# A change to a kernel

A Trainium2 kernel in raw Bass. Each change is traced through the code before it is run; then its result is given, and at the end why.

## The inputs

From the reference program:

~~~python
kernel_name = 'mk_adj_resnorm_d4_adj_r2_8b119c'
~~~

The reference program's inputs, by name, type and shape:

~~~text
x: float32 [64, 128, 256]
adj: float32 [64, 128, 128]
L0_gnn_Wq_w: float32 [256, 256]
L0_gnn_Wq_b: float32 [256]
L0_gnn_Wk_w: float32 [256, 256]
L0_gnn_Wk_b: float32 [256]
L0_gnn_Wv_w: float32 [256, 256]
L0_gnn_Wv_b: float32 [256]
L1_gnn_W1: float32 [256, 256]
L1_gnn_b1: float32 [256]
L1_gnn_W2: float32 [256, 256]
L1_gnn_b2: float32 [256]
L1_gnn_W3: float32 [256, 256]
L1_gnn_b3: float32 [256]
L2_gnn_W1: float32 [512, 256]
L2_gnn_b1: float32 [512]
L2_gnn_gamma: float32 [512]
L2_gnn_beta: float32 [512]
L2_gnn_W2: float32 [256, 512]
L2_gnn_b2: float32 [256]
L3_gnn_Wq: float32 [256, 256]
L3_gnn_bq: float32 [256]
L3_gnn_Wk: float32 [256, 256]
L3_gnn_bk: float32 [256]
L3_gnn_Wv: float32 [256, 256]
L3_gnn_bv: float32 [256]
L3_gnn_Wo: float32 [256, 256]
L3_gnn_bo: float32 [256]
~~~

## The kernel

This version passes the check below. Parts that the changes do not touch are left out, as marked.

~~~python
from contextlib import ExitStack
# ... lines 2 to 7 stand in the diff
P = 128
D = 256
C = D // P
GB = 4
N4 = GB * P
HID = 512
HC = HID // P
HEADS = 8
DH = D // HEADS
JR = P // DH
EPS = 1e-5
# ... lines 19 to 48 stand in the diff
        ps4 = ps[:].rearrange("p k (b n) -> p k b n", b=GB)
        ps2 = ps[:].rearrange("p k (b n) -> p k b n", b=2)
        packed = sb("packed", [P, PACKED])
        w = {}
        at = 0
# ... lines 54 to 77 stand in the diff
        adjB = sb("adjB", [P, GB, P])
        hT = sb("hT", [P, GB, P]); cnt = sb("cnt", [P, 3, GB]); bhT = sb("bhT", [P, GB, P + 1])
        dn = sb("dn", [P, 5, GB]); gm = sb("gm", [P, GB, P]); gmT = sb("gmT", [P, GB, P]);
# ... lines 81 to 90 stand in the diff
        rstd = [sb(f"rstd{i}", [P, GB]) for i in range(4)]
        held = sb("held", [P, 1])
# ... lines 93 to 98 stand in the diff
        s0_done = sem("s0_done"); e0_ready = sem("e0_ready"); p0_ready = sem("p0_ready")
        p0T_done = sem("p0T_done"); p0T_ready = sem("p0T_ready"); att_done = sem("att_done")
        rs0_ready = sem("rs0_ready"); off0_ready = sem("off0_ready"); xb_ready = sem("xb_ready"); res0_ready = sem("res0_ready")
        norm_step = [sem(f"norm{i}_step") for i in range(4)]
        rstd_ready = [sem(f"rstd{i}_ready") for i in range(4)]
        x0_ready = sem("x0_ready"); ax_done = sem("ax_done"); ax_ready = sem("ax_ready")
        z1_done = sem("z1_done"); z1_ready = sem("z1_ready"); s2_done = sem("s2_done"); s2_ready = sem("s2_ready")
        z2_done = sem("z2_done"); z2_ready = sem("z2_ready"); s3_done = sem("s3_done"); s3_ready = sem("s3_ready")
        x0b_ready = sem("x0b_ready"); gcn_done = sem("gcn_done"); res1_ready = sem("res1_ready"); x1_ready = sem("x1_ready")
        inc_step = sem("inc_step"); inc_ready = sem("inc_ready"); gram_done = sem("gram_done")
        degree_step = sem("degree_step"); gm_ready = sem("gm_ready"); gmT_done = sem("gmT_done"); gmT_ready = sem("gmT_ready")
        gx_done = sem("gx_done"); gx_ready = sem("gx_ready"); up_done = sem("up_done"); up_ready = sem("up_ready")
        sq_ready = sem("sq_ready"); sqs_step = sem("sqs_step"); sqs_ready = sem("sqs_ready")
        down_done = sem("down_done"); var_step = sem("var_step"); h_rstd_ready = sem("h_rstd_ready"); y2_ready = sem("y2_ready")
        x1d_step = sem("x1d_step"); x1d_ready = sem("x1d_ready"); hyper_done = sem("hyper_done")
        res2_ready = sem("res2_ready"); x2_ready = sem("x2_ready"); x2T_done = sem("x2T_done"); x2T_ready = sem("x2T_ready")
        qk_done = sem("qk_done"); qk_ready = sem("qk_ready"); v3_done = sem("v3_done"); v3_ready = sem("v3_ready")
        s3h_done = sem("mha_scores_done"); masked_ready = sem("masked_ready"); mx_step = sem("mx_step")
        mx_ready = sem("mx_ready"); exp_ready = sem("exp_ready"); den_step = sem("den_step"); pr_ready = sem("pr_ready")
        prT_done = sem("prT_done"); prT_act = sem("prT_even_ready"); prT_dve = sem("prT_odd_ready")
        ctx_done = sem("ctx_done"); ctx_ready = sem("ctx_ready"); x2b_ready = sem("x2b_ready")
        wo_done = sem("wo_done"); res3_ready = sem("res3_ready"); x3_ready = sem("x3_ready")
        block = ctx.enter_context(nc.Block())
        def run(eng, steps, last_in_loop=NG - 1):
            def turn(t):
                for stage, name in SCHEDULE:
                    back = "ABC".index(stage)
                    if name in steps and not (isinstance(t, int) and not 0 <= t - back < NG):
                        steps[name](t - back)
            for t in range(3):
                turn(t)
            with eng.Fori(3, last_in_loop + 1) as t:
                turn(t)
            for t in range(last_in_loop + 1, NG + 2):
                turn(t)
# ... lines 134 to 140 stand in the diff
            return isinstance(g, int) and g == NG - 1
        @block.sync
        def _(sp):
            sp.dma_start(packed[:, 0:FIRST], A["weights"][:, 0:FIRST]).then_inc(setup_in, 16)
            sp.dma_start(rows[:], A["rows"].partition_broadcast(P)).then_inc(setup_in, 16)
            sp.dma_start(xT[:], A["xT"][0]).then_inc(xT_in, 16)
            sp.dma_start(adjA[:], A["adj"][0]).then_inc(adjA_in, 16)
            sp.dma_start(x[:], A["x"][0]).then_inc(x_in, 16)
            sp.dma_start(adjTA[:], A["adjT"][0]).then_inc(adjTA_in, 16)
            sp.dma_start(packed[:, FIRST:PACKED], A["weights"][:, FIRST:PACKED]).then_inc(weights_in, 16)
            sp.dma_start(adjB[:], A["adj"][0]).then_inc(adjB_in, 16)
            def next_xT(g):
                if not final(g):
                    sp.wait_ge(s0_done, g + 1)
                    sp.dma_start(xT[:], A["xT"][g + 1]).then_inc(xT_in, 16)
            def next_adjA(g):
                if not final(g):
                    sp.wait_ge(p0_ready, GB * g + GB)
                    sp.dma_start(adjA[:], A["adj"][g + 1]).then_inc(adjA_in, 16)
            def next_x(g):
                if not final(g):
                    sp.wait_ge(res0_ready, GB * g + GB)
                    sp.dma_start(x[:], A["x"][g + 1]).then_inc(x_in, 16)
            def next_adjTA(g):
                if not final(g):
                    sp.wait_ge(gcn_done, 2 * g + 2)
                    sp.wait_ge(inc_ready, g + 1)
                    sp.dma_start(adjTA[:], A["adjT"][g + 1]).then_inc(adjTA_in, 16)
            def next_adjB(g):
                if not final(g):
                    sp.wait_ge(masked_ready, GB * g + GB)
                    sp.dma_start(adjB[:], A["adj"][g + 1]).then_inc(adjB_in, 16)
# ... lines 173 to 185 stand in the diff
                    mm(ps[:, m, 0:D], wq0[:, o, m * P:(m + 1) * P], wk0[:, o, :], o, C)
                for o in range(C):
                    mm(ps[:, m, D:D + 1], wk0[:, o, m * P:(m + 1) * P], bq0[:, o, :], o, C)
# ... lines 189 to 198 left out
            pe.wait_ge(weights_in, 16)
            for o in range(C):
                last = mm(ps[:, 5, 0:D], rep[:, C + HC + o, :], w_o[:, o, :], o, C)
# ... lines 202 to 214 stand in the diff
                    if b < 2:
                        if not first(g):
# ... lines 217 to 225 stand in the diff
                    for c in range(C):
                        last = mm(ps4[:, 0, b], tT[:, c, b * P:(b + 1) * P], xT[:, c, b * P:(b + 1) * P], c, C)
                last.then_inc(s0_done, 1)
            def att_turn(g):
# ... lines 230 to 233 left out
            def att_out(g, pair):
                pe.wait_ge(p0T_ready, g + 1)
                for b in (2 * pair, 2 * pair + 1):
# ... lines 237 to 240 left out
                    else:
                        pe.wait_ge(res0_ready, GB * g + b - 1)
# ... lines 243 to 288 stand in the diff
                else:
                    pe.wait_ge(p0T_ready, g + 1)
                for b in (2 * pair, 2 * pair + 1):
                    last = mm(ps[:, pair, (b % 2) * (P + 1):(b % 2 + 1) * (P + 1)], hT[:, b, :], bhT[:, b, :])
                last.then_inc(gram_done, 1)
# ... lines 294 to 300 stand in the diff
                    pe.wait_ge(masked_ready, GB * g)
                for b in range(GB):
                    pe.wait_ge(x1_ready, GB * g + b + 1)
                    for c in range(C):
                        last = mm(ps4[:, 6 + c, b], x1[:, b, c * P:(c + 1) * P], gmT[:, b, :])
# ... lines 306 to 314 stand in the diff
                for b in (2 * half, 2 * half + 1):
                    if b == 3 and not first(g):
                        pe.wait_ge(res3_ready, 2 * g)
                    for f in range(HC):
                        mm(ps[:, 4 + b, 0:D + 1], upT[:, f, b * P:(b + 1) * P], w_down[:, f, :], f, HC)
                pe.wait_ge(sqs_ready, g + 1)
                for b in (2 * half, 2 * half + 1):
                    mm(ps[:, 4 + b, D + 1:D + 2], sqs[:, 0, b * P:(b + 1) * P], mean_mat[:, 0:1]).then_inc(down_done, 1)
            def hyper_out(g):
# ... lines 324 to 328 left out
            def mha_xt(g):
                for b in range(GB):
                    pe.wait_ge(x2_ready, GB * g + b + 1)
                    for c in range(C):
# ... lines 333 to 352 stand in the diff
                else:
                    pe.wait_ge(masked_ready, GB * g + 2)
# ... lines 355 to 360 left out
                last.then_inc(s3h_done, 1)
            def mha_turn(g, b):
# ... lines 363 to 369 stand in the diff
                last.then_inc(prT_done, 1)
            def mha_ctx(g, pair):
                pe.wait_ge(v3_ready, 2 * g + pair + 1)
                pe.wait_ge(prT_act, GB * g + 2 * pair + 2)
                pe.wait_ge(prT_dve, GB * g + 2 * pair + 2)
                for bb in range(2):
                    b = 2 * pair + bb
                    for i in range(C):
                        for j in range(JR):
                            h = JR * i + j
                            last = mm(ps4[j * DH:(j + 1) * DH, 4 + 2 * pair, 2 * i + bb], v3[:, b, h * DH:(h + 1) * DH],
                                      prT[:, bb, 2 * j + i, :])
                last.then_inc(ctx_done, 1)
# ... lines 383 to 387 left out
                last.then_inc(wo_done, 1)
            run(pe, {
# ... lines 390 to 396 stand in the diff
                "mha_scores0": lambda g: mha_scores(g, 0), "mha_scores1": lambda g: mha_scores(g, 1),
                "mha_turn0": lambda g: mha_turn(g, 0), "mha_turn1": lambda g: mha_turn(g, 1),
# ... lines 399 to 401 left out
        @block.scalar
        def _(act):
# ... lines 404 to 410 stand in the diff
                    act.copy(raw0[:, b:b + 1], ps[:, 2 + b % 2, D:D + 1])
                    act.copy(v0[:, b, 0:D], ps[:, 2 + b % 2, 0:D]).then_inc(v0_ready, 1)
                act.wait_ge(v0_ready, GB * g + GB)
                act.activation(off0[:], raw0[:], ACT.Identity, bias=c0[:]).then_inc(off0_ready, 1)
            def att_scores(g):
                act.wait_ge(s0_done, g + 1)
                act.wait_ge(off0_ready, g + 1)
                for b in range(GB):
                    act.activation(e0[:, b, :], ps4[:, 0, b], ACT.Exp, bias=off0[:, b:b + 1]).then_inc(e0_ready, 1)
            def att_turn(g):
                act.wait_ge(p0T_done, g + 1)
                act.copy(p0T[:], ps[:, 1, :]).then_inc(p0T_ready, 1)
            def mha_v(g, k):
                act.wait_ge(v3_done, 2 * g + k + 1)
                act.copy(v3[:, 2 * k:2 * k + 2, :], ps2[:, 2 + k]).then_inc(v3_ready, 1)
# ... lines 426 to 452 stand in the diff
                    act.copy(gxT[:, c, :], ps[:, 6 + c, :]).then_inc(gx_ready, 1)
            def hyper_up(g):
                for f in range(HC):
                    act.wait_ge(up_done, 4 * g + f + 1)
                    act.activation(upT[:, f, :], ps[:, 4 + f, :], ACT.Relu, bias=b_up[:, f, :]).then_inc(up_ready, 1)
            def squares(g):
# ... lines 459 to 463 left out
            def mha_xt(g):
                act.wait_ge(x2T_done, g + 1)
                for c in range(C):
                    act.copy(x2T[:, c, :], ps[:, 6 + c, :]).then_inc(x2T_ready, 1)
            def mha_qk(g):
                for m in range(2 * C):
                    act.wait_ge(qk_done, 4 * g + m + 1)
                    act.activation(qkT[:, m, :], ps[:, 4 + m, :], ACT.Identity, bias=b_qk[:, m, :]).then_inc(qk_ready, 1)
# ... lines 472 to 476 left out
            def mha_turn(g, b):
                act.wait_ge(prT_done, GB * g + b + 1)
                act.copy(prT[:, b % 2, 0:4, :], ps4[:, turn_bank(b)]).then_inc(prT_act, 1)
# ... lines 480 to 490 stand in the diff
                "mha_exp2": lambda g: mha_exp(g, 2), "mha_exp3": lambda g: mha_exp(g, 3),
                "mha_turn0": lambda g: mha_turn(g, 0), "mha_turn1": lambda g: mha_turn(g, 1),
                "mha_turn2": lambda g: mha_turn(g, 2), "mha_turn3": lambda g: mha_turn(g, 3),
                "mha_ctx0": lambda g: mha_ctx(g, 0), "mha_ctx1": lambda g: mha_ctx(g, 1)})
        @block.vector
        def _(dve):
            dve.memset(ones[:], 1.0)
            dve.memset(mean_mat[:], 1.0 / HID)
            dve.memset(v0[:, :, D:D + 1], 1.0).then_inc(ones_ready, 1)
# ... lines 500 to 506 left out
            for c in range(C):
                last = dve.tensor_scalar(rep[:, C + HC + c, :], ones[:], w["bv3"][:, c, :], None, ALU.mult)
# ... lines 509 to 517 stand in the diff
                last = dve.tensor_scalar(w_down[:, f, 0:D], w_down[:, f, 0:D], gam[:, f, :], None, ALU.mult)
            last.then_inc(scaled_ready, 1)
            dve.wait_ge(setup_mm, 2)
            dve.tensor_tensor(r_o, r_o, ps[:, 5, 0:D], ALU.add)
            for f in range(HC):
# ... lines 523 to 528 stand in the diff
                n = 2 * len(pairs)
                for b in range(bs.start, bs.stop):
# ... lines 531 to 536 left out
                dve.tensor_scalar(var[i][:, bs], mv[i][:, bs, 1], EPS, None, ALU.add).then_inc(norm_step[i], len(pairs))
            def scale(i, g, pairs, t, ready):
                dve.wait_ge(rstd_ready[i], 2 * g + pairs[-1] + 1)
                for b in range(2 * pairs[0], 2 * pairs[-1] + 2):
                    dve.tensor_scalar(t[:, b, :], t[:, b, :], mv[i][:, b, 0:1], rstd[i][:, b:b + 1], ALU.subtract,
                                      ALU.mult).then_inc(ready, 1)
            def x0_stats(g):
                dve.wait_ge(res0_ready, GB * g + GB)
                stats(0, g, (0, 1), x0)
            def x0_norm(g):
                scale(0, g, (0, 1), x0, x0_ready)
            def x1_stats(g):
                dve.wait_ge(res1_ready, 2 * g + 2)
                stats(1, g, (0, 1), x1)
            def x1_norm(g):
                scale(1, g, (0, 1), x1, x1_ready)
            def x2_stats(g):
                dve.wait_ge(res2_ready, 2 * g + 2)
                stats(2, g, (0, 1), x2)
            def x2_norm(g):
# ... lines 557 to 561 left out
            def att_scores(g):
# ... lines 563 to 566 left out
            def att_out(g, pair):
                dve.wait_ge(xb_ready, g + 1)
                for b in (2 * pair, 2 * pair + 1):
                    dve.wait_ge(att_done, GB * g + b + 1)
                    dve.reciprocal(rs0[:, b:b + 1], ps[:, 2 + b % 2, D:D + 1]).then_inc(rs0_ready, 1)
# ... lines 572 to 582 stand in the diff
                dve.wait_ge(adjTA_in, 16 * g + 16)
                dve.tensor_scalar(hT[:], adjTA[:], 0.0, None, ALU.not_equal).then_inc(inc_step, 1)
                dve.tensor_copy(bhT[:, :, P:P + 1], adjTA[:, :, 0:1])
                step(1)
                dve.tensor_reduce(cnt[:, 0, :], hT[:], AX.X, ALU.add).then_inc(inc_step, 1)
# ... lines 588 to 593 left out
            def gram_scale(g):
# ... lines 595 to 614 left out
            def hyper_down(g, half):
                def step(k):
                    dve.wait_ge(var_step, 8 * g + 4 * half + k)
                bs = slice(2 * half, 2 * half + 2)
                dve.wait_ge(down_done, GB * g + 2 * half + 2)
                for b in (2 * half, 2 * half + 1):
                    last = dve.tensor_copy(mom[:, b, :], ps[:, 4 + b, D:D + 2])
                last.then_inc(var_step, 1)
                step(1)
                dve.tensor_tensor(hv[:, 0, bs], mom[:, bs, 0], mom[:, bs, 0], ALU.mult).then_inc(var_step, 1)
                step(2)
                dve.tensor_tensor(hv[:, 1, bs], mom[:, bs, 1], hv[:, 0, bs], ALU.subtract).then_inc(var_step, 1)
                step(3)
                dve.tensor_scalar(hv[:, 2, bs], hv[:, 1, bs], 0.0, EPS, ALU.max, ALU.add).then_inc(var_step, 1)
                dve.wait_ge(h_rstd_ready, 2 * g + half + 1)
                for b in (2 * half, 2 * half + 1):
                    dve.scalar_tensor_tensor(out=y2[:, b, :], in0=ps[:, 4 + b, 0:D], scalar=hv[:, 3, b:b + 1],
                                             in1=r_down[:], op0=ALU.mult, op1=ALU.add).then_inc(y2_ready, 1)
            def hyper_out(g):
# ... lines 634 to 651 left out
            def mha_div(g, b):
                dve.wait_ge(exp_ready, HEADS * (GB * g + b + 1))
                dve.reciprocal(den[:, b, 1, :], den[:, b, 0, :]).then_inc(den_step, 1)
            def mha_turn(g, b):
                dve.wait_ge(prT_done, GB * g + b + 1)
                dve.tensor_copy(prT[:, b % 2, 4:8, :], ps4[:, turn_bank(b) + 1]).then_inc(prT_dve, 1)
            def mha_wo(g, pair):
# ... lines 659 to 662 left out
                bs = slice(2 * pair, 2 * pair + 2)
                dve.tensor_tensor(x3[:, bs, :], ps2[:, 5 + 2 * pair], x2[:, bs, :], ALU.add).then_inc(res3_ready, 1)
# ... lines 665 to 671 stand in the diff
                "x3_norm0": lambda g: x3_norm(g, 0), "x3_norm1": lambda g: x3_norm(g, 1),
                "mha_scores0": lambda g: mha_scores(g, 0), "mha_scores1": lambda g: mha_scores(g, 1),
# ... lines 674 to 681 left out
        def _(pool):
            pool.memset(neg_half[:], -0.5)
            pool.memset(ident[:], 0.0).then_inc(ident_ready, 1)
# ... lines 685 to 692 left out
            def att_t(g):
                pool.wait_ge(x_in, 16 * g + 16)
                pool.tensor_tensor(x[:], x[:], r_v0[:].unsqueeze(1).broadcast_to([P, GB, D]), ALU.add).then_inc(xb_ready, 1)
            def x0_stats(g):
                inv_sqrt(0, g, (0, 1))
            def x1_stats(g):
                inv_sqrt(1, g, (0, 1))
            def x2_stats(g):
                inv_sqrt(2, g, (0, 1))
            def x0_bias(g):
                pool.wait_ge(ax_done, g + 1)
                pool.tensor_tensor(x0[:], x0[:], r_g3[:].unsqueeze(1).broadcast_to([P, GB, D]), ALU.add).then_inc(x0b_ready, 1)
            def x1_twice(g):
                pool.wait_ge(gx_done, g + 1)
                pool.tensor_tensor(x1[:], x1[:], x1[:], ALU.add).then_inc(x1d_step, 1)
                pool.wait_ge(x1d_step, g + 1)
                pool.tensor_tensor(x1[:], x1[:], r_b2[:].unsqueeze(1).broadcast_to([P, GB, D]), ALU.add).then_inc(x1d_ready, 1)
            def squares(g):
                pool.wait_ge(sq_ready, 4 * g + 2)
                pool.tensor_tensor(sqs[:, 1, :], sq[:, 0, :], sq[:, 1, :], ALU.add).then_inc(sqs_step, 1)
                pool.wait_ge(sqs_step, 2 * g + 1)
                pool.wait_ge(sq_ready, 4 * g + 3)
                pool.tensor_tensor(sqs[:, 0, :], sqs[:, 1, :], sq[:, 2, :], ALU.add).then_inc(sqs_step, 1)
                pool.wait_ge(sqs_step, 2 * g + 2)
                pool.wait_ge(sq_ready, 4 * g + 4)
                pool.tensor_tensor(sqs[:, 0, :], sqs[:, 0, :], sq[:, 3, :], ALU.add).then_inc(sqs_ready, 1)
            def hyper_down(g, half):
                pool.wait_ge(var_step, 8 * g + 4 * half + 4)
                bs = slice(2 * half, 2 * half + 2)
                pool.tensor_tensor(hv[:, 3, bs], hv[:, 2, bs], neg_half[:, bs], ALU.pow).then_inc(h_rstd_ready, 1)
            def x3_norm(g, pair):
                inv_sqrt(3, g, (pair,))
            def x2_bias(g):
                pool.wait_ge(x2T_done, g + 1)
                pool.tensor_tensor(x2[:], x2[:], r_o[:].unsqueeze(1).broadcast_to([P, GB, D]), ALU.add).then_inc(x2b_ready, 1)
            def mha_div(g, b):
# ... lines 729 to 736 stand in the diff
                "hyper_down0": lambda g: hyper_down(g, 0), "hyper_down1": lambda g: hyper_down(g, 1),
                "mha_div0": lambda g: mha_div(g, 0), "mha_div1": lambda g: mha_div(g, 1),
                "mha_div2": lambda g: mha_div(g, 2), "mha_div3": lambda g: mha_div(g, 3)})
def kernel(**inputs):
    import numpy as np
    import concourse.bacc as bacc
    from concourse.bass_utils import run_bass_kernel_spmd
    v = {k: np.asarray(a) for k, a in inputs.items()}
    x, adj = v["x"], v["adj"]
    n = x.shape[0] // GB
    def grouped(a):
        return np.ascontiguousarray(a.reshape(n, GB, *a.shape[1:]).transpose(0, 2, 1, 3))
# ... lines 749 to 755 stand in the diff
        "WdownT": filled(v["L2_gnn_W2"].T, 1),
        "Wqk3T": np.concatenate([v["L3_gnn_Wq"].T, v["L3_gnn_Wk"].T], axis=1),
# ... lines 758 to 763 left out
    xT = x.reshape(n, GB, P, C, P).transpose(0, 4, 3, 1, 2).reshape(n, P, C, N4)
# ... lines 765 to 767 left out
    A = {k: nc.dram_tensor(f"in_{k}", a.shape, F32, kind="ExternalInput").ap() for k, a in arrays.items()}
    A["out"] = nc.dram_tensor("out_x", (n, P, GB, D), F32, kind="ExternalOutput").ap()
# ... lines 770 to 773 left out
~~~

## The check

Each version is built for the chip and then run in the instruction-level simulator with its race detector on. The run must end, and the outputs must be finite and agree with the reference within bounds. A version can fail by a data race, a semaphore race, a deadlock, NaN or inf, wrong values, a read of memory that it has not written, or a refusal by the build. The simulator fills memory that was never written with NaN and refuses most reads of bytes that still belong to an earlier tile.

## Change 1, to the kernel above

~~~diff
--- before.py
+++ after.py
@@ -2,6 +2,7 @@
 import concourse.bass as bass
 from concourse import mybir
 F32 = mybir.dt.float32
+F32R = mybir.dt.float32r
 ALU = mybir.AluOpType
 ACT = mybir.ActivationFunctionType
 AX = mybir.AxisListType
@@ -19,30 +20,32 @@
 ATT = 2.0 * DH ** -0.5
 WEIGHTS = [
     ("Wq0", C, D), ("Wk0", C, D), ("bq0", C, 1), ("bk0", C, 1), ("b1", C, 1), ("b2", C, 1), ("bup", HC, 1), ("gamma", HC, 1),
-    ("beta", HC, 1), ("bqk3", 2 * C, 1), ("bv3", C, 1), ("Wv0T", C, D + 1), ("WdownT", HC, D + 1),
+    ("beta", HC, 1), ("bqk3", 2 * C, 1), ("bv3", C, 1), ("Wv0T", C, D + 2), ("WdownT", HC, D + 1),
     ("W1", C, D), ("W2", C, D), ("W3", C, D), ("WupT", C, HID), ("Wqk3T", C, 2 * D), ("Wv3T", C, D), ("WoT", C, D),
 ]
 PACKED = sum(c * n for _, c, n in WEIGHTS)
 FIRST = sum(c * n for _, c, n in WEIGHTS[:13])
 ROWS = ["bv0", "b3", "bdown", "bo3"]
 SCHEDULE = [
-    ("A", "att_t"), ("C", "mha_xt"), ("B", "gcn_3a"), ("B", "x1_stats"), ("C", "x2_bias"), ("B", "x1_norm"), ("C", "mha_qk"),
-    ("A", "incidence"), ("A", "att_v"), ("A", "att_scores"), ("C", "mha_scores0"), ("C", "mha_v0"), ("A", "att_turn"),
-    ("A", "gram0"), ("C", "mha_max0"), ("C", "mha_exp0"), ("C", "mha_max1"), ("C", "mha_scores1"), ("C", "mha_v1"),
-    ("C", "mha_exp1"), ("A", "gram1"), ("C", "mha_div0"), ("C", "mha_max2"), ("A", "att_out0"), ("B", "hyper_x"),
-    ("C", "mha_max3"), ("A", "att_out1"), ("C", "mha_div1"), ("A", "x0_stats"), ("A", "gram_scale"), ("A", "x0_norm"),
-    ("C", "mha_exp2"), ("C", "mha_exp3"), ("B", "hyper_up"), ("A", "gcn_ax"), ("C", "mha_turn0"), ("C", "mha_turn1"),
-    ("C", "mha_div2"), ("A", "gcn_1"), ("C", "mha_ctx0"), ("A", "gcn_2s0"), ("C", "mha_div3"), ("A", "x0_bias"), ("B", "squares"),
-    ("C", "mha_wo0"), ("C", "mha_turn2"), ("C", "mha_turn3"), ("C", "x3_norm0"), ("A", "gcn_2s1"), ("C", "mha_ctx1"),
-    ("B", "x1_twice"), ("B", "hyper_down0"), ("C", "mha_wo1"), ("B", "hyper_down1"), ("A", "gcn_2a"), ("B", "hyper_out"),
-    ("B", "x2_stats"), ("B", "x2_norm"), ("C", "x3_norm1"), ("A", "gcn_3s"), ("A", "gram_turn"),
+    ("A", "att_t"), ("B", "gcn_3a0"), ("C", "mha_xt"), ("B", "gcn_3a1"), ("B", "x1_stats"), ("C", "x2_bias"),
+    ("B", "x1_norm"), ("C", "mha_qk"), ("A", "incidence"), ("A", "att_v"), ("A", "att_scores"), ("C", "mha_scores0"),
+    ("C", "mha_v0"), ("A", "att_turn"), ("A", "gram0"), ("C", "mha_max0"), ("C", "mha_exp0"), ("C", "mha_max1"),
+    ("C", "mha_scores1"), ("C", "mha_v1"), ("C", "mha_exp1"), ("A", "gram1"), ("C", "mha_div0"), ("C", "mha_max2"),
+    ("A", "att_out0"), ("B", "hyper_x"), ("A", "att_out1"), ("C", "mha_div1"), ("A", "x0_stats"), ("A", "x0_norm"),
+    ("A", "gram_scale"), ("C", "mha_exp2"), ("B", "hyper_up"), ("B", "x1_twice"), ("C", "mha_turn0"), ("C", "mha_turn1"),
+    ("A", "gcn_ax"), ("A", "x0_bias"), ("C", "mha_max3"), ("C", "mha_div2"), ("A", "gcn_1"), ("C", "mha_ctx0"),
+    ("C", "mha_exp3"), ("A", "gcn_2s0"), ("C", "mha_wo0"), ("C", "mha_div3"), ("A", "gcn_2s1"), ("B", "squares"),
+    ("C", "mha_turn2"), ("C", "mha_turn3"), ("C", "x3_norm0"), ("A", "gcn_2a"), ("C", "mha_ctx1"), ("B", "hyper_down0"),
+    ("A", "x_split"), ("C", "mha_wo1"), ("B", "hyper_down1"), ("A", "x_rest"), ("A", "gcn_3s0"), ("B", "hyper_out"),
+    ("B", "x2_stats"), ("B", "x2_norm"), ("C", "x3_norm1"), ("A", "gcn_3s1"), ("A", "gram_turn"),
 ]
+PARTED = ["Wv0T", "W1", "WupT", "Wqk3T", "Wv3T"]
 def build(nc, A):
     NG = A["x"].shape[0]
     ctx = ExitStack()
     with ctx:
-        def sb(name, shape):
-            return ctx.enter_context(nc.sbuf_tensor(name, shape, F32))
+        def sb(name, shape, dtype=F32):
+            return ctx.enter_context(nc.sbuf_tensor(name, shape, dtype))
         def sem(name):
             return ctx.enter_context(nc.semaphore(name))
         ps = ctx.enter_context(nc.psum_tensor("ps", [P, 8, 512], F32))
@@ -54,24 +57,28 @@
         for name, chunks, width in WEIGHTS:
             w[name] = packed[:, at:at + chunks * width].rearrange("p (c n) -> p c n", c=chunks)
             at += chunks * width
-        wq0, wk0, w_v0 = w["Wq0"], w["Wk0"], w["Wv0T"]
-        w_g1, w_g2, w_g3, w_up, w_down = w["W1"], w["W2"], w["W3"], w["WupT"], w["WdownT"]
-        w_qk, w_v3, w_o = w["Wqk3T"], w["Wv3T"], w["WoT"]
+        wq0, wk0 = w["Wq0"], w["Wk0"]
+        w_g2, w_g3, w_down, w_o = w["W2"], w["W3"], w["WdownT"], w["WoT"]
         bq0, bk0, b_g1, b_g2, b_up = w["bq0"], w["bk0"], w["b1"], w["b2"], w["bup"]
         gam, bet, b_qk = w["gamma"], w["beta"], w["bqk3"]
-        w_att = sb("w_att", [P, C, D])
+        w["att"] = sb("w_att", [P, C, D])
+        high = {name: sb(f"{name}_high", list(w[name].shape), F32R) for name in ["att"] + PARTED}
+        rest = {name: sb(f"{name}_rest", list(w[name].shape), F32R) for name in ["att"] + PARTED}
         t0 = sb("t0", [P, C])
         rows = sb("rows", [P, len(ROWS), D])
         r_v0, r_g3, r_b2, r_o = (rows[:, i] for i in range(len(ROWS)))
         c0 = sb("c0", [P, 1])
         r_down = sb("r_down", [P, D])
-        ident = sb("ident", [P, P]); ones = sb("ones", [P, P]); rep = sb("rep", [P, 2 * C + HC, P])
+        ident = sb("ident", [P, P]); ones = sb("ones", [P, P])
         mean_mat = sb("mean_mat", [P, P])
         x = sb("x", [P, GB, D]); xT = sb("xT", [P, C, N4])
         adjA = sb("adjA", [P, GB, P]); adjTA = sb("adjTA", [P, GB, P])
-        tT = sb("tT", [P, C, N4]); axT = sb("axT", [P, C, N4])
-        gxT = z1T = z2T = tT
-        s2 = s3 = axT[:].rearrange("p c n -> p (c n)").rearrange("p (b d) -> p b d", b=GB)
+        tT = sb("tT", [P, C, N4])
+        z1T = z2T = tT
+        s2 = s3 = sb("s2_s3", [P, GB, D])
+        x2T = gxT = axT = sb("fT_high", [P, C, N4], F32R)
+        fT_rest = sb("fT_rest", [P, C, N4], F32R)
+        xT_high = sb("xT_high", [P, C, N4], F32R); xT_rest = sb("xT_rest", [P, C, N4], F32R)
         v0 = sb("v0", [P, GB, D + 1]); off0 = sb("off0", [P, GB]); raw0 = sb("raw0", [P, GB]); e0 = sb("e0", [P, GB, P]); p0 = sb("p0", [P, GB, P])
         p0T = sb("p0T", [P, N4]); rs0 = sb("rs0", [P, GB]); x0 = sb("x0", [P, GB, D])
         x1 = sb("x1", [P, GB, D])
@@ -81,10 +88,11 @@
         upT = sb("upT", [P, HC, N4]); sq = sb("sq", [P, HC, N4]); sqs = sb("sqs", [P, 2, N4])
         mom = sb("mom", [P, GB, 2]); hv = sb("hv", [P, 4, GB]); y2 = sb("y2", [P, GB, D])
         x2 = sb("x2", [P, GB, D])
-        x2T = sb("x2T", [P, C, N4]); qkT = sb("qkT", [P, 2 * C, N4]); v3 = sb("v3", [P, GB, D])
+        qkT = sb("qkT", [P, 2 * C, N4]); v3 = sb("v3", [P, GB, D])
         mx = sb("mx", [P, GB, 2, HEADS]); den = sb("den", [P, GB, 2, HEADS])
         pr = sb("pr", [P, GB, HEADS, P]); prT = sb("prT", [P, 2, HEADS, P]); ctxT = sb("ctxT", [P, C, 2, P])
         x3 = sb("x3", [P, GB, D])
+        rep = prT[:].rearrange("p t h n -> p (t h) n")
         st = [sb(f"st{i}", [P, GB, 6]) for i in range(4)]
         mv = [sb(f"mv{i}", [P, GB, 2]) for i in range(4)]
         var = [sb(f"var{i}", [P, GB]) for i in range(4)]
@@ -93,6 +101,8 @@
         neg_half = sb("neg_half", [P, GB])
         setup_in = sem("setup_in"); weights_in = sem("weights_in"); ident_ready = sem("ident_ready"); setup_done = sem("setup_done")
         ones_ready = sem("ones_ready"); scaled_ready = sem("scaled_ready"); setup_mm = sem("setup_mm"); consts_ready = sem("consts_ready")
+        parts_high = sem("parts_high"); parts_ready = sem("parts_ready"); x_high_ready = sem("x_high_ready"); x_rest_ready = sem("x_rest_ready")
+        ax_rest = sem("ax_rest"); gx_rest = sem("gx_rest"); x2T_rest = sem("x2T_rest")
         x_in = sem("x_in"); xT_in = sem("xT_in"); adjA_in = sem("adjA_in"); adjTA_in = sem("adjTA_in")
         adjB_in = sem("adjB_in"); out_stored = sem("out_stored")
         t_done = sem("t_done"); t_ready = sem("t_ready"); v0_done = sem("v0_done"); v0_ready = sem("v0_ready")
@@ -134,7 +144,7 @@
         def ahead(n, k, g):
             return n * (min(g + k, NG - 1) + 1) if isinstance(g, int) else n * (g + k + 1)
         def turn_bank(b):
-            return 4 if b in (0, 3) else 6
+            return 4 + 2 * (b % 2)
         def first(g):
             return isinstance(g, int) and g == 0
         def final(g):
@@ -173,13 +183,25 @@
             def store(g):
                 sp.wait_ge(x3_ready, GB * g + GB)
                 sp.dma_start(A["out"][g], x3[:]).then_inc(out_stored, 16)
-            run(sp, {"att_scores": next_xT, "att_turn": next_adjA, "att_out1": next_x, "gcn_3a": next_adjTA,
+            run(sp, {"att_scores": next_xT, "att_turn": next_adjA, "att_out1": next_x, "gcn_3a1": next_adjTA,
                      "mha_scores1": next_adjB, "x3_norm1": store}, NG - 2)
             sp.wait_ge(out_stored, 16 * NG)
         @block.tensor
         def _(pe):
             def mm(out, lhsT, rhs, k=0, n=1):
                 return pe.matmul(out, lhsT, rhs, start=(k == 0), stop=(k == n - 1))
+            def high_passes(out, weight, cols, data, c):
+                mm(out, high[weight][:, c, cols], data[:, c, :], 2 * c, 3 * C)
+                mm(out, rest[weight][:, c, cols], data[:, c, :], 2 * c + 1, 3 * C)
+            def rest_pass(out, weight, cols, data_rest, c):
+                return mm(out, high[weight][:, c, cols], data_rest[:, c, :], 2 * C + c, 3 * C)
+            def passes(out, weight, data, data_rest, b):
+                n = slice(b * P, (b + 1) * P)
+                for c in range(C):
+                    mm(out, data[:, c, n], high[weight][:, c, :], 3 * c, 3 * C)
+                    mm(out, data[:, c, n], rest[weight][:, c, :], 3 * c + 1, 3 * C)
+                    last = mm(out, data_rest[:, c, n], high[weight][:, c, :], 3 * c + 2, 3 * C)
+                return last
             pe.wait_ge(consts_ready, 1)
             for m in range(C):
                 for o in range(C):
@@ -202,13 +224,18 @@
             last.then_inc(setup_mm, 1)
             pe.wait_ge(setup_done, 1)
             pe.wait_ge(ident_ready, 2)
+            pe.wait_ge(parts_ready, 1)
             def att_t(g):
-                pe.wait_ge(xT_in, 16 * g + 16)
+                pe.wait_ge(x_high_ready, g + 1)
                 for m in range(C):
-                    if not first(g):
-                        pe.wait_ge(s3_ready, 2 * g - 1 + m)
-                    for c in range(C):
-                        last = mm(ps[:, m, :], w_att[:, c, m * P:(m + 1) * P], xT[:, c, :], c, C)
+                    if m == 1 and not first(g):
+                        pe.wait_ge(gmT_ready, g)
+                    for c in range(C):
+                        high_passes(ps[:, 1 - m, :], "att", slice(m * P, (m + 1) * P), xT_high, c)
+                pe.wait_ge(x_rest_ready, g + 1)
+                for m in range(C):
+                    for c in range(C):
+                        last = rest_pass(ps[:, 1 - m, :], "att", slice(m * P, (m + 1) * P), xT_rest, c)
                     last.then_inc(t_done, 1)
             def att_v(g):
                 for b in range(GB):
@@ -217,9 +244,7 @@
                             pe.wait_ge(res1_ready, 2 * g)
                     else:
                         pe.wait_ge(v0_ready, GB * g + b - 1)
-                    for c in range(C):
-                        last = mm(ps[:, 2 + b % 2, 0:D + 1], xT[:, c, b * P:(b + 1) * P], w_v0[:, c, :], c, C)
-                    last.then_inc(v0_done, 1)
+                    passes(ps[:, 2 + b % 2, 0:D + 2], "Wv0T", xT_high, xT_rest, b).then_inc(v0_done, 1)
             def att_scores(g):
                 pe.wait_ge(t_ready, 2 * g + 2)
                 for b in range(GB):
@@ -243,46 +268,46 @@
                     mm(ps[:, 2 + b % 2, 0:D + 1], p0T[:, b * P:(b + 1) * P], v0[:, b, 0:D + 1]).then_inc(att_done, 1)
             def gcn_ax(g):
                 pe.wait_ge(adjTA_in, 16 * g + 16)
-                pe.wait_ge(gm_ready, 2 * g + 2)
                 for b in range(GB):
                     pe.wait_ge(x0_ready, GB * g + b + 1)
                     for c in range(C):
-                        last = mm(ps4[:, c, b], x0[:, b, c * P:(c + 1) * P], adjTA[:, b, :])
+                        last = mm(ps4[:, 2 + c, b], x0[:, b, c * P:(c + 1) * P], adjTA[:, b, :])
                 last.then_inc(ax_done, 1)
             def gcn_1(g):
                 pe.wait_ge(ax_ready, 2 * g + 2)
+                pe.wait_ge(gm_ready, 2 * g + 2)
                 for m in range(C):
                     for c in range(C):
-                        last = mm(ps[:, 2 + m, :], w_g1[:, c, m * P:(m + 1) * P], axT[:, c, :], c, C)
+                        high_passes(ps[:, m, :], "W1", slice(m * P, (m + 1) * P), axT, c)
+                pe.wait_ge(ax_rest, 2 * g + 2)
+                for m in range(C):
+                    for c in range(C):
+                        last = rest_pass(ps[:, m, :], "W1", slice(m * P, (m + 1) * P), fT_rest, c)
                     last.then_inc(z1_done, 1)
             def gcn_2s(g, pair):
                 pe.wait_ge(z1_ready, 2 * g + 2)
                 for b in (2 * pair, 2 * pair + 1):
                     for c in range(C):
-                        last = mm(ps2[:, b // 2, b % 2], z1T[:, c, b * P:(b + 1) * P], w_g2[:, c, :], c, C)
+                        last = mm(ps2[:, 2 + b // 2, b % 2], z1T[:, c, b * P:(b + 1) * P], w_g2[:, c, :], c, C)
                     if b % 2:
                         last.then_inc(s2_done, 1)
             def gcn_2a(g):
                 for b in range(GB):
                     pe.wait_ge(s2_ready, 2 * g + 1 + b // 2)
                     for m in range(C):
-                        last = mm(ps4[:, 2 + m, b], s2[:, b, m * P:(m + 1) * P], adjTA[:, b, :])
+                        last = mm(ps4[:, m, b], s2[:, b, m * P:(m + 1) * P], adjTA[:, b, :])
                 last.then_inc(z2_done, 1)
-            def gcn_3s(g):
+            def gcn_3s(g, pair):
                 pe.wait_ge(z2_ready, 2 * g + 2)
-                for b in range(GB):
-                    for c in range(C):
-                        last = mm(ps2[:, b // 2, b % 2], z2T[:, c, b * P:(b + 1) * P], w_g3[:, c, :], c, C)
-                    if b % 2:
-                        last.then_inc(s3_done, 1)
-            def gcn_3a(g):
-                for b in range(GB):
-                    pe.wait_ge(s3_ready, 2 * g + 1 + b // 2)
-                    if b == 2:
-                        pe.wait_ge(gmT_ready, g + 1)
-                    last = mm(ps2[:, 3 - b // 2, b % 2], adjTA[:, b, :], s3[:, b, :])
-                    if b % 2:
-                        last.then_inc(gcn_done, 1)
+                for b in (2 * pair, 2 * pair + 1):
+                    for c in range(C):
+                        last = mm(ps2[:, 2 + b // 2, b % 2], z2T[:, c, b * P:(b + 1) * P], w_g3[:, c, :], c, C)
+                last.then_inc(s3_done, 1)
+            def gcn_3a(g, pair):
+                pe.wait_ge(s3_ready, 2 * g + 1 + pair)
+                for b in (2 * pair, 2 * pair + 1):
+                    last = mm(ps2[:, 2 + pair, b % 2], adjTA[:, b, :], s3[:, b, :])
+                last.then_inc(gcn_done, 1)
             def gram(g, pair):
                 if pair == 0:
                     pe.wait_ge(inc_ready, g + 1)
@@ -294,7 +319,7 @@
             def gram_turn(g):
                 for b in range(GB):
                     pe.wait_ge(gm_ready, 2 * g + 1 + b // 2)
-                    last = pe.transpose(ps4[:, 2, b], gm[:, b, :], ident[:])
+                    last = pe.transpose(ps4[:, 0, b], gm[:, b, :], ident[:])
                 last.then_inc(gmT_done, 1)
             def hyper_x(g):
                 if not first(g):
@@ -306,9 +331,14 @@
                 last.then_inc(gx_done, 1)
             def hyper_up(g):
                 for f in range(HC):
+                    if f == 2:
+                        pe.wait_ge(gx_rest, 2 * g + 2)
                     for c in range(C):
                         pe.wait_ge(gx_ready, 2 * g + c + 1)
-                        last = mm(ps[:, 4 + f, :], w_up[:, c, f * P:(f + 1) * P], gxT[:, c, :], c, C)
+                        high_passes(ps[:, 4 + f, :], "WupT", slice(f * P, (f + 1) * P), gxT, c)
+                for f in range(HC):
+                    for c in range(C):
+                        last = rest_pass(ps[:, 4 + f, :], "WupT", slice(f * P, (f + 1) * P), fT_rest, c)
                     last.then_inc(up_done, 1)
             def hyper_down(g, half):
                 pe.wait_ge(up_ready, 4 * g + 4)
@@ -333,20 +363,23 @@
                         last = pe.transpose(ps4[:, 6 + c, b], x2[:, b, c * P:(c + 1) * P], ident[:])
                 last.then_inc(x2T_done, 1)
             def mha_qk(g):
-                pe.wait_ge(x2T_ready, 2 * g + 2)
                 for m in range(2 * C):
-                    for c in range(C):
-                        last = mm(ps[:, 4 + m, :], w_qk[:, c, m * P:(m + 1) * P], x2T[:, c, :], c, C)
+                    if m == 2:
+                        pe.wait_ge(x2T_rest, 2 * g + 2)
+                    for c in range(C):
+                        pe.wait_ge(x2T_ready, 2 * g + c + 1)
+                        high_passes(ps[:, 4 + m, :], "Wqk3T", slice(m * P, (m + 1) * P), x2T, c)
+                for m in range(2 * C):
+                    for c in range(C):
+                        last = rest_pass(ps[:, 4 + m, :], "Wqk3T", slice(m * P, (m + 1) * P), fT_rest, c)
                     last.then_inc(qk_done, 1)
             def mha_v(g, pair):
                 if pair == 0:
                     pe.wait_ge(res1_ready, ahead(2, 1, g))
                     pe.wait_ge(v0_ready, ahead(GB, 2, g))
                 for b in (2 * pair, 2 * pair + 1):
-                    for c in range(C):
-                        last = mm(ps2[:, 2 + b // 2, b % 2], x2T[:, c, b * P:(b + 1) * P], w_v3[:, c, :], c, C)
-                    if b % 2:
-                        last.then_inc(v3_done, 1)
+                    last = passes(ps2[:, 2 + pair, b % 2], "Wv3T", x2T, fT_rest, b)
+                last.then_inc(v3_done, 1)
             def mha_scores(g, pair):
                 if pair == 0:
                     pe.wait_ge(qk_ready, 4 * g + 4)
@@ -363,7 +396,7 @@
                 pe.wait_ge(pr_ready, GB * g + b + 1)
                 if b < 2:
                     pe.wait_ge(up_ready, ahead(4, 1, g) - 2 + 2 * b)
-                if b == 3:
+                if b == 2:
                     pe.wait_ge(res3_ready, 2 * g + 1)
                 for k in range(HEADS):
                     last = pe.transpose(ps4[:, turn_bank(b) + k // 4, k % 4], pr[:, b, k, :], ident[:])
@@ -390,7 +423,8 @@
                 "att_t": att_t, "att_v": att_v, "att_scores": att_scores, "att_turn": att_turn, "att_out0": lambda g: att_out(g, 0), "att_out1": lambda g: att_out(g, 1),
                 "gcn_ax": gcn_ax, "gram0": lambda g: gram(g, 0), "gram1": lambda g: gram(g, 1), "gcn_1": gcn_1, "gram_turn": gram_turn, "gcn_2a": gcn_2a,
                 "gcn_2s0": lambda g: gcn_2s(g, 0), "gcn_2s1": lambda g: gcn_2s(g, 1),
-                "gcn_3s": gcn_3s, "gcn_3a": gcn_3a, "hyper_x": hyper_x, "hyper_up": hyper_up,
+                "gcn_3s0": lambda g: gcn_3s(g, 0), "gcn_3s1": lambda g: gcn_3s(g, 1),
+                "gcn_3a0": lambda g: gcn_3a(g, 0), "gcn_3a1": lambda g: gcn_3a(g, 1), "hyper_x": hyper_x, "hyper_up": hyper_up,
                 "hyper_down0": lambda g: hyper_down(g, 0), "hyper_down1": lambda g: hyper_down(g, 1),
                 "hyper_out": hyper_out, "mha_xt": mha_xt, "mha_qk": mha_qk,
                 "mha_v0": lambda g: mha_v(g, 0), "mha_v1": lambda g: mha_v(g, 1),
@@ -404,7 +438,7 @@
             def att_t(g):
                 for m in range(C):
                     act.wait_ge(t_done, 2 * g + m + 1)
-                    act.activation(tT[:, m, :], ps[:, m, :], ACT.Identity, bias=t0[:, m:m + 1]).then_inc(t_ready, 1)
+                    act.activation(tT[:, m, :], ps[:, 1 - m, :], ACT.Identity, bias=t0[:, m:m + 1]).then_inc(t_ready, 1)
             def att_v(g):
                 for b in range(GB):
                     act.wait_ge(v0_done, GB * g + b + 1)
@@ -426,27 +460,32 @@
             def gcn_ax(g):
                 act.wait_ge(ax_done, g + 1)
                 for c in range(C):
-                    act.copy(axT[:, c, :], ps[:, c, :]).then_inc(ax_ready, 1)
+                    act.copy(axT[:, c, :], ps[:, 2 + c, :]).then_inc(ax_ready, 1)
             def gcn_1(g):
                 for m in range(C):
                     act.wait_ge(z1_done, 2 * g + m + 1)
-                    act.activation(z1T[:, m, :], ps[:, 2 + m, :], ACT.Relu, bias=b_g1[:, m, :]).then_inc(z1_ready, 1)
+                    act.activation(z1T[:, m, :], ps[:, m, :], ACT.Relu, bias=b_g1[:, m, :]).then_inc(z1_ready, 1)
             def gcn_2s(g, k):
                 act.wait_ge(s2_done, 2 * g + k + 1)
-                act.copy(s2[:, 2 * k:2 * k + 2, :], ps2[:, k]).then_inc(s2_ready, 1)
+                act.copy(s2[:, 2 * k:2 * k + 2, :], ps2[:, 2 + k]).then_inc(s2_ready, 1)
             def gcn_2a(g):
                 act.wait_ge(z2_done, g + 1)
                 for m in range(C):
-                    act.activation(z2T[:, m, :], ps[:, 2 + m, :], ACT.Relu, bias=b_g2[:, m, :]).then_inc(z2_ready, 1)
-            def gcn_3s(g):
-                for k in range(2):
-                    act.wait_ge(s3_done, 2 * g + k + 1)
-                    act.copy(s3[:, 2 * k:2 * k + 2, :], ps2[:, k]).then_inc(s3_ready, 1)
+                    act.activation(z2T[:, m, :], ps[:, m, :], ACT.Relu, bias=b_g2[:, m, :]).then_inc(z2_ready, 1)
+            def gcn_3s(g, k):
+                act.wait_ge(s3_done, 2 * g + k + 1)
+                act.copy(s3[:, 2 * k:2 * k + 2, :], ps2[:, 2 + k]).then_inc(s3_ready, 1)
+            def x_high(g):
+                act.wait_ge(xT_in, 16 * g + 16)
+                act.copy(xT_high[:], xT[:]).then_inc(x_high_ready, 1)
+            def x_split(g):
+                if not final(g):
+                    x_high(g + 1)
             def gram_turn(g):
                 act.wait_ge(gmT_done, g + 1)
                 if not first(g):
                     act.wait_ge(hyper_done, 2 * g)
-                act.copy(gmT[:], ps4[:, 2]).then_inc(gmT_ready, 1)
+                act.copy(gmT[:], ps4[:, 0]).then_inc(gmT_ready, 1)
             def hyper_x(g):
                 act.wait_ge(gx_done, g + 1)
                 for c in range(C):
@@ -480,11 +519,17 @@
             def mha_ctx(g, pair):
                 act.wait_ge(ctx_done, 2 * g + pair + 1)
                 act.copy(ctxT[:].rearrange("p i b n -> p (i b) n"), ps4[:, 4 + 2 * pair]).then_inc(ctx_ready, 1)
+            x_high(0)
+            act.wait_ge(weights_in, 16)
             act.wait_ge(setup_done, 1)
+            for name in ["att"] + PARTED:
+                last = act.copy(high[name][:], w[name][:])
+            last.then_inc(parts_high, 1)
             run(act, {
                 "att_t": att_t, "att_v": att_v, "att_scores": att_scores, "att_turn": att_turn, "gcn_ax": gcn_ax, "gcn_1": gcn_1,
                 "mha_v0": lambda g: mha_v(g, 0), "mha_v1": lambda g: mha_v(g, 1),
-                "gram_turn": gram_turn, "gcn_2a": gcn_2a, "gcn_3s": gcn_3s,
+                "gram_turn": gram_turn, "gcn_2a": gcn_2a, "x_split": x_split,
+                "gcn_3s0": lambda g: gcn_3s(g, 0), "gcn_3s1": lambda g: gcn_3s(g, 1),
                 "gcn_2s0": lambda g: gcn_2s(g, 0), "gcn_2s1": lambda g: gcn_2s(g, 1), "squares": squares,
                 "hyper_x": hyper_x, "hyper_up": hyper_up, "mha_xt": mha_xt, "mha_qk": mha_qk,
                 "mha_exp0": lambda g: mha_exp(g, 0), "mha_exp1": lambda g: mha_exp(g, 1),
@@ -509,9 +554,9 @@
             last.then_inc(consts_ready, 1)
             dve.wait_ge(setup_mm, 1)
             for m in range(C):
-                dve.tensor_copy(w_att[:, m, :], ps[:, m, 0:D])
+                dve.tensor_copy(w["att"][:, m, :], ps[:, m, 0:D])
                 dve.tensor_copy(t0[:, m:m + 1], ps[:, m, D:D + 1])
-                dve.tensor_copy(w_v0[:, m, D:D + 1], ps[:, m, D + 1:D + 2])
+                dve.tensor_copy(w["Wv0T"][:, m, D:D + 1], ps[:, m, D + 1:D + 2])
             dve.tensor_copy(c0[:], ps[:, 2, 0:1])
             dve.tensor_copy(r_down[:], ps[:, 3, 0:D])
             for f in range(HC):
@@ -523,6 +568,14 @@
                 last = dve.tensor_tensor(w_down[:, f, 0:D], w_down[:, f, 0:D], ps[:, 4, 0:D], ALU.subtract)
             last.then_inc(setup_done, 1)
             dve.wait_ge(setup_done, 1)
+            dve.wait_ge(parts_high, 1)
+            for name in ["att"] + PARTED:
+                last = dve.tensor_tensor(rest[name][:], w[name][:], high[name][:], ALU.subtract)
+            last.then_inc(parts_ready, 1)
+            def residue(g, bank, high_part, high_ready, ready):
+                for c in range(C):
+                    dve.wait_ge(high_ready, C * g + c + 1)
+                    dve.tensor_tensor(fT_rest[:, c, :], ps[:, bank + c, :], high_part[:, c, :], ALU.subtract).then_inc(ready, 1)
             def stats(i, g, pairs, t):
                 bs = slice(2 * pairs[0], 2 * pairs[-1] + 2)
                 base = 5 * (2 * g + pairs[0])
@@ -572,11 +625,16 @@
                     dve.wait_ge(rs0_ready, GB * g + b + 1)
                     dve.scalar_tensor_tensor(out=x0[:, b, :], in0=ps[:, 2 + b % 2, 0:D], scalar=rs0[:, b:b + 1], in1=x[:, b, :],
                                              op0=ALU.mult, op1=ALU.add).then_inc(res0_ready, 1)
-            def gcn_3a(g):
-                for k in range(2):
-                    dve.wait_ge(gcn_done, 2 * g + k + 1)
-                    dve.wait_ge(x0b_ready, g + 1)
-                    dve.tensor_tensor(x1[:, 2 * k:2 * k + 2, :], ps2[:, 3 - k], x0[:, 2 * k:2 * k + 2, :], ALU.add).then_inc(res1_ready, 1)
+            def gcn_3a(g, k):
+                dve.wait_ge(gcn_done, 2 * g + k + 1)
+                dve.wait_ge(x0b_ready, g + 1)
+                dve.tensor_tensor(x1[:, 2 * k:2 * k + 2, :], ps2[:, 2 + k], x0[:, 2 * k:2 * k + 2, :], ALU.add).then_inc(res1_ready, 1)
+            def mha_xt(g):
+                residue(g, 6, x2T, x2T_ready, x2T_rest)
+            def hyper_x(g):
+                residue(g, 6, gxT, gx_ready, gx_rest)
+            def gcn_ax(g):
+                residue(g, 2, axT, ax_ready, ax_rest)
             def incidence(g):
                 def step(k):
                     dve.wait_ge(inc_step, 4 * g + k)
@@ -665,7 +723,8 @@
             run(dve, {
                 "att_scores": att_scores, "incidence": incidence, "gram_scale": gram_scale,
                 "att_out0": lambda g: att_out(g, 0), "att_out1": lambda g: att_out(g, 1),
-                "gcn_3a": gcn_3a, "hyper_down0": lambda g: hyper_down(g, 0), "hyper_down1": lambda g: hyper_down(g, 1),
+                "gcn_3a0": lambda g: gcn_3a(g, 0), "gcn_3a1": lambda g: gcn_3a(g, 1),
+                "mha_xt": mha_xt, "hyper_x": hyper_x, "gcn_ax": gcn_ax, "hyper_down0": lambda g: hyper_down(g, 0), "hyper_down1": lambda g: hyper_down(g, 1),
                 "hyper_out": hyper_out,
                 "x0_stats": x0_stats, "x1_stats": x1_stats, "x2_stats": x2_stats,
                 "x0_norm": x0_norm, "x1_norm": x1_norm, "x2_norm": x2_norm,
@@ -729,8 +788,16 @@
                 pool.wait_ge(den_step, GB * g + b + 1)
                 pool.tensor_tensor(pr[:, b], pr[:, b], den[:, b, 1, :].unsqueeze(2).broadcast_to([P, HEADS, P]),
                                    ALU.mult).then_inc(pr_ready, 1)
+            def x_rest(g):
+                pool.wait_ge(x_high_ready, g + 1)
+                pool.tensor_tensor(xT_rest[:], xT[:], xT_high[:], ALU.subtract).then_inc(x_rest_ready, 1)
+            def next_x_rest(g):
+                if not final(g):
+                    x_rest(g + 1)
+            x_rest(0)
             pool.wait_ge(setup_done, 1)
             run(pool, {
+                "x_rest": next_x_rest,
                 "att_t": att_t, "x0_bias": x0_bias, "x2_bias": x2_bias, "x1_twice": x1_twice, "squares": squares,
                 "x0_stats": x0_stats, "x1_stats": x1_stats, "x2_stats": x2_stats,
                 "x3_norm0": lambda g: x3_norm(g, 0), "x3_norm1": lambda g: x3_norm(g, 1),
@@ -749,7 +816,7 @@
     def filled(a, k):
         return np.concatenate([a, np.zeros((a.shape[0], k), a.dtype)], axis=1)
     w = {
-        "Wq0": v["L0_gnn_Wq_w"], "Wk0": v["L0_gnn_Wk_w"], "Wv0T": filled(v["L0_gnn_Wv_w"].T, 1),
+        "Wq0": v["L0_gnn_Wq_w"], "Wk0": v["L0_gnn_Wk_w"], "Wv0T": filled(v["L0_gnn_Wv_w"].T, 2),
         "bq0": v["L0_gnn_Wq_b"], "bk0": v["L0_gnn_Wk_b"],
         "W1": v["L1_gnn_W1"], "W2": v["L1_gnn_W2"], "W3": v["L1_gnn_W3"], "b1": v["L1_gnn_b1"], "b2": v["L1_gnn_b2"],
         "WupT": v["L2_gnn_W1"].T, "bup": v["L2_gnn_b1"], "gamma": v["L2_gnn_gamma"], "beta": v["L2_gnn_beta"],
~~~

### Trace

**Step 1. The diff, hunk by hunk.**
- F32R is added.
- `Wv0T` widens to D+2. `SCHEDULE` is reordered: `gcn_3a` and `gcn_3s` are split by pair, and `x_split` and `x_rest` are new A stages. `sb` takes a dtype.
- `high`/`rest` F32R weight pairs are added. `s2_s3` gets its own buffer. `x2T = gxT = axT` share `fT_high`. `fT_rest`, `xT_high` and `xT_rest` are new.
- The old `x2T` goes, and `rep` becomes a view of `prT`.
- Semaphores `parts_high`, `parts_ready`, `x_high_ready`, `x_rest_ready`, `ax_rest`, `gx_rest` and `x2T_rest` are added.
- `turn_bank` gives 4, 6, 4, 6.
- SP keys its adjTA load on `gcn_3a1`.
- PE: three-pass matmuls are used. att_t banks are swapped, gcn_ax uses banks 2-3, gcn_1 and gcn_2a use 0-1, gcn_2s, gcn_3s and gcn_3a use 2-3, and gram_turn uses bank 0.
- ACT: banks follow PE, and `x_high`, `x_split` and the weight copies are added.
- DVE: weight rests and `residue` are added.
- Pool: `x_rest(0)` and `next_x_rest` are added.
- Host: `filled(..., 2)`.

**Step 2. Space.** In floats per partition:
- packed 7202, high and rest 8200, w_att 512: 15914.
- t0, rows, c0, r_down, ident, ones, mean_mat: 1667, giving 17581.
- x, xT, adjA, adjTA, tT, s2_s3: 5120, giving 22701.
- fT pair and xT pair: 4096, giving 26797.
- The attention buffers, x0 and x1: 4624, giving 31421.
- adjB through gmT: 2596, giving 34017.
- upT, sq, sqs, mom, hv, y2, x2: 7192, giving 41209.
- qkT, v3, mx, den, pr, prT, ctxT, x3: 10880, giving 52089.
- Statistics: about 165, giving about 52254.

That is about 209,016 bytes. The Trainium skill's SBUF page puts the usable amount near 208 KiB, 212,992 bytes. It fits, with small padding to spare.

**Step 3. Operands.** Every split matmul has F32R on both sides: `high[weight]`/`rest[weight]` against `xT_high`, `fT_high` or their rests. The scores matmul keeps `tT` and `xT`, both F32. Width D+2 = 258 fits one bank. Column D+1 of `Wv0T` is zero from `filled(..., 2)`, and `packed` is loaded before `act.wait_ge(weights_in, 16)`. ACT and DVE write all F32R buffers in SBUF, and Pool writes `xT_rest` from SBUF inputs. The Trainium skill does not give further F32R operand rules.

**Step 4. Does `rep` over `prT` get overwritten early?** `rep` has indices up to 7 of 16. Its matmuls precede `setup_mm`, which DVE awaits before `setup_done`; ACT and DVE write `prT` only in the run. The alias is closed.

**Step 5. The shared `fT_high`.** In one turn PE runs mha_xt, mha_qk, mha_v0, mha_v1, hyper_x, hyper_up, gcn_ax, gcn_1. ACT overwrites it after `x2T_done`, `gx_done` or `ax_done`, each on a PE instruction behind the previous readers; the tensor page says matmuls complete in program order. DVE's reads of the old high part precede `x2T_rest`, `gx_rest` and `ax_rest`, and PE waits on those before its rest passes. `fT_rest` is written after the matching high copy, so its old PE readers are done as well.

**Step 6. PSUM banks.**
- Banks 6-7 after mha_xt: PE writes bank 6 at `m == 2` behind `x2T_rest` 2g+2. hyper_up has the same guard with `gx_rest` at `f == 2`.
- Banks 2-3 after gcn_ax: gcn_2s follows `z1_ready`, hence gcn_1's wait on `ax_rest`. ACT and DVE reads of one bank are ordered by `dve.wait_ge(high_ready, C * g + c + 1)`.
- Bank 0: gcn_1 waits for `gm_ready` 2g+2, and gram_turn comes behind `z2_ready` through gcn_3s. att_t's `m == 1` targets bank 0 behind `gmT_ready` g.
- Banks 4-5 for turn 2 are behind `res3_ready` 2g+1.
- Interleaved accumulation groups in att_t, gcn_1, hyper_up and mha_qk each sit in their own bank, so no start flag clears another group's bits.

**Step 7. Reuse of `xT`, `xT_high`, `xT_rest`.** SP loads xT(g+1) after `s0_done` g+1. That depends on `t_ready`, then `t_done`, then `x_rest_ready` g+1, so both splitters have read the old data; att_v precedes att_scores on PE. `x_high(g+1)` waits for `xT_in`, and so inherits this. No race.

**Step 8. Counts on the split at the first trips.** `x_high(0)` waits for 16, which the setup load gives. At turn 0, `x_split(0)` calls `x_high(1)`, waiting for 32; SP's `next_xT(0)` supplies it. Trip 3, inside the loop, waits for 16·4+16 = 80, supplied by `next_xT(3)`. These trips work.

**Step 9. The last trip: does the `final` guard fire on ACT?** The guard is `isinstance(g, int) and g == NG - 1`. It is false for any loop register. `run` has the default `last_in_loop=NG - 1` and issues `eng.Fori(3, last_in_loop + 1)`, followed by `range(last_in_loop + 1, NG + 2)`. The end is therefore exclusive, and the loop covers t = 3..NG−1. SP passes `NG - 2`, so its turn NG−1 is unrolled with an int and the guard fires. ACT's call ends `"mha_ctx1": lambda g: mha_ctx(g, 1)})`, with no third argument, and that line is unchanged. Its turn t = NG−1 is inside the loop, where g is a register.

For t = NG−1, ACT executes `x_high(NG)`: `act.wait_ge(xT_in, 16 * g + 16)` with g = NG, thus 16·NG+16. Supply: one setup load plus `next_xT` for g = 0..NG−2, which is NG loads and 16·NG. The wait is 16 short for ever.

**Step 10. Could NG be so small that the loop is empty?** With NG = 3, SP would run turns 0-2 and then `range(2, 5)`, repeating turn 2. The SP call needs NG ≥ 5 for its loop, `Fori(3, NG - 1)`, not to be empty, and the given kernel passes. With NG ≥ 5, ACT's loop always contains t = NG−1.

**Step 11. The same on Pool.** Its call ends with `"mha_div3": lambda g: mha_div(g, 3)})`, also the default. `next_x_rest(NG−1)` waits for `x_high_ready` NG+1, which ACT never reaches. Downstream, ACT never performs gcn_3s0 of group NG−1, so PE's gcn_3a0 starves on `s3_ready` and SP never sees the last `x3_ready`.

**Step 12. Weighing.** Buffers, banks and space close on the printed lines. The tail of the split does not: ACT waits for an input group that nobody loads. It happens on every schedule once the last group enters the loop. A build refusal over F32R would come earlier, but no printed line points to one. The forecast is a hang in turn NG−1, with ACT stuck on `xT_in`.

Verdict before the run: it deadlocks (chance of passing: 4 in 100).

### Result

The version deadlocked.

~~~text
DeadlockException: Deadlock detected!
simulate(): machine quiescent with 50 timeline(s) still parked — deadlock:
  core 0 I-1480: parked on SemWait { wait: SyncWait { sync_type: semaphore, id: 153, ant_name: Some("s3_ready"), wait_mode: sem_ge_imm, wait_value: Some(31), wait_reg: None }, receive_overhead_ns: 29 }
  core 0 I-152: parked on SemWait { wait: SyncWait { sync_type: semaphore, id: 202, ant_name: Some("x3_ready"), wait_mode: sem_ge_imm, wait_value: Some(56), wait_reg: None }, receive_overhead_ns: 0 }
  core 0 I-2395: parked on SemWait { wait: SyncWait { sync_type: semaphore, id: 116, ant_name: Some("xT_in"), wait_mode: sem_ge_reg, wait_value:
~~~

## Trying a fix

Steps 9 and 11 found this. `s3_ready` 31 is group 15's first pair, so NG is likely 16; the cut `xT_in` line, `sem_ge_reg`, fits ACT's in-loop wait. `x3_ready` 56 is SP's group 13. Both ACT and Pool need SP's `NG - 2` bound, so that `final` fires.

~~~diff
--- before.py
+++ after.py
@@ -537,5 +537,5 @@
                 "mha_turn0": lambda g: mha_turn(g, 0), "mha_turn1": lambda g: mha_turn(g, 1),
                 "mha_turn2": lambda g: mha_turn(g, 2), "mha_turn3": lambda g: mha_turn(g, 3),
-                "mha_ctx0": lambda g: mha_ctx(g, 0), "mha_ctx1": lambda g: mha_ctx(g, 1)})
+                "mha_ctx0": lambda g: mha_ctx(g, 0), "mha_ctx1": lambda g: mha_ctx(g, 1)}, NG - 2)
         @block.vector
         def _(dve):
@@ -804,5 +804,5 @@
                 "hyper_down0": lambda g: hyper_down(g, 0), "hyper_down1": lambda g: hyper_down(g, 1),
                 "mha_div0": lambda g: mha_div(g, 0), "mha_div1": lambda g: mha_div(g, 1),
-                "mha_div2": lambda g: mha_div(g, 2), "mha_div3": lambda g: mha_div(g, 3)})
+                "mha_div2": lambda g: mha_div(g, 2), "mha_div3": lambda g: mha_div(g, 3)}, NG - 2)
 def kernel(**inputs):
     import numpy as np
~~~

Turn NG-1 is now unrolled on ACT and Pool with an integer group, so `x_split` and `x_rest` skip the group that SP never loads. Every other stage still runs once per group, and the `x_high_ready` and `x_rest_ready` counts end at NG, which is all that PE asks. Earlier turns keep their waits. What remains open is the drain after the last group and the numerical agreement of the F32R passes, which the hang kept from being compared. Chance of passing: 88 in 100.

The patched version passed the check.

The run confirms the missing bound as the whole fault in the simulator; the patched version was not run on a chip. The patch cures: each engine skips only a split of a group that does not exist. It gives up nothing of the change, only moving one turn out of each loop. `NG - 2` as the default of `run` would be another place. No run tested the ACT and Pool hunks singly.

## Why change 1 failed

A wait needs enough increments, and a guard that tests `isinstance(g, int)` protects it only where `g` is an int in the turn that runs the last group, as in an unrolled turn. The rule is the code's own. Before the change, SP's loads were the printed users of `final`, and SP already passed `NG - 2`; the default bound on ACT and Pool did no harm.

A chip would hang too, since the debugging page lists unsatisfiable semaphore waits as a cause; not run.

The trace in hindsight. The forecast was right, and Steps 9 and 11 decided it; both hold. With NG = 16, as the message suggests, ACT's wait is 272 against 256 and Pool's 17 against 16.

In the message SP parks at `x3_ready` 56, for g = 13: Pool stops in `x_rest` of turn 15, before that turn's `x3_norm1`.

Step 4 leans partly on left-out lines about `rep`. The simulated run settles the doubt in Step 12 about a refusal over F32R, and the patched version's pass settles the alias and bank doubts for the simulator only.

To carry over. When a prefetch stage guarded by an `isinstance(g, int)` last-group test is added to an engine, check that engine's own loop bound against the stage: for the guard to fire, the turn in which the stage runs the last group must give it an int `g`, as an unrolled turn does. Otherwise, with `g` a loop register, the guard cannot fire, and the wait exceeds the loads unless the supplier issues one more.
